# A change to a kernel

A Trainium2 kernel in raw Bass. Each change is traced through the code before it is run; then its result is given, and at the end why.

## The inputs

From the reference program:

~~~python
kernel_name = 'mk_early_fusion_d1_tok_img512_r4_c38b35'
~~~

The reference program's inputs, by name, type and shape:

~~~text
x: float32 [128, 3, 224, 224]
txt: float32 [128, 32, 128]
L0_tok_W: float32 [128, 2352]
L0_tok_b: float32 [128]
L0_tok_class_token: float32 [1, 128]
L0_tok_pos_embed: float32 [65, 128]
L0_attn_wq: complex64 [8, 16, 16]
L0_attn_wk: complex64 [8, 16, 16]
L0_attn_wv: complex64 [8, 16, 16]
L0_attn_w1: complex64 [128, 128]
L0_attn_w2: complex64 [128, 128]
L0_attn_gn_scale: float32 [128]
L0_attn_gn_bias: float32 [128]
L0_ffn_ln1_g: float32 [128]
L0_ffn_ln1_b: float32 [128]
L0_ffn_Wq: float32 [128, 128]
L0_ffn_bq: float32 [128]
L0_ffn_Wk: float32 [128, 128]
L0_ffn_bk: float32 [128]
L0_ffn_Wv: float32 [128, 128]
L0_ffn_bv: float32 [128]
L0_ffn_Wo: float32 [128, 128]
L0_ffn_bo: float32 [128]
L0_ffn_gate_W: float32 [128, 8]
L0_ffn_gate_b: float32 [8]
L0_ffn_W1: float32 [8, 128, 512]
L0_ffn_b1: float32 [8, 512]
L0_ffn_W2: float32 [8, 512, 128]
L0_ffn_b2: float32 [8, 128]
~~~

## The kernel

This version passes the check below. Parts that the changes do not touch are left out, as marked.

~~~python
from contextlib import ExitStack
import concourse.bass as bass
from concourse import mybir
import numpy as np
F32 = mybir.dt.float32
BF16 = mybir.dt.bfloat16
I32 = mybir.dt.int32
U32 = mybir.dt.uint32
ALU = mybir.AluOpType
ACT = mybir.ActivationFunctionType
AX = mybir.AxisListType
P = 128
B, CH, IMG, PATCH = 128, 3, 224, 28
NPATCH = (IMG // PATCH) ** 2
TXT = 32
S = 1 + NPATCH + TXT
H, DH = 8, 16
E, FF = 8, 512
G = 4
NG = B // G
N = G * S
NPG = G * NPATCH
IN_D = CH * PATCH * PATCH
KC = -(-IN_D // P)
KTAIL = IN_D - (KC - 1) * P
XP = [0, 6, 12, 18, KC]
FB = FF // P
HB = 48
ROW = 2 * P + 2
REG = B * S + P
SLOTS = 6
NT = -(-(B * S // P + E) // SLOTS) * SLOTS
PACK = FF + FB + P
NO_TOKEN = 1 << 20
EPS = 1e-5
def _pack(*fields):
    at, n = {}, 0
    for name, width in fields:
        at[name] = (n, width)
        n += width
    return at, n
CONST, CONST_W = _pack(
# ... lines 43 to 46 left out
WEIGHT, WEIGHT_W = _pack(
    ("wqr_t", P), ("wqi_t", P), ("wkr_t", P), ("wki_t", P), ("wvr_t", P), ("wvi_t", P),
    ("w1", P), ("w2", P), ("Wq", P), ("Wk", P), ("Wv", P), ("Wo_t", P), ("gate_W", E), ("gate_b", E))
COLUMN = ["tok_b", "cls", "gn_scale", "gn_bias", "ln1_g", "ln1_b", "bq", "bk", "bv", "bo"]
BANKS = {
# ... lines 52 to 58 left out
LAG = {"A": 0, "B": 1, "C": 2}
MIDDLE = [
# ... lines 61 to 65 left out
EARLY = 3
CHUNKS = {("A.scores", 0): (0, 1, 0, 1), ("A.scores", 1): (0, 1, 0, 1), ("A.scores", 2): (0, 1, 0, 1),
# ... lines 68 to 78 left out
BANK_OF = {use: bank for bank, uses in BANKS.items() for use in uses}
def fills(i, use):
    uses = BANKS[BANK_OF[use]]
    upto = uses[:uses.index(use) + 1]
    if not isinstance(i, int):
        return i * len(uses) + (len(upto) - sum(LAG[u[0]] for u in uses))
    before = sum(min(max(i - LAG[u[0]], 0), NG) for u in uses)
    return before + sum(0 <= i - LAG[u[0]] < NG for u in upto)
def later(i, stage):
    return not (isinstance(i, int) and i <= LAG[stage])
def fusion(nc, x_main, x_tail, w_main, w_tail, txt_t, pos_t, consts, weights, columns, token_no,
           exp_w1, exp_w2, no_token, out, rows, table):
    with ExitStack() as ctx:
        con = ctx.enter_context(nc.sbuf_tensor("con", [P, CONST_W], F32))
        w1e = ctx.enter_context(nc.sbuf_tensor("w1e", [P, E, PACK], F32))
        w2e = ctx.enter_context(nc.sbuf_tensor("w2e", [P, E, FB * P], F32))
        run = ctx.enter_context(nc.sbuf_tensor("run", [P, E], F32))
        blank = ctx.enter_context(nc.sbuf_tensor("blank", [P, ROW], F32))
        banks = {n: ctx.enter_context(nc.psum_tensor(f"bank_{n}", [P, 512], F32)) for n in BANKS}
        s_ew = ctx.enter_context(nc.semaphore("expert_weights_loaded"))
        s_scat = ctx.enter_context(nc.semaphore("rows_scattered"))
        s_blank = ctx.enter_context(nc.semaphore("blank_rows_written"))
        place_tokens(nc, banks, con, w1e, w2e, run, blank, s_ew, s_scat, s_blank,
                     x_main, x_tail, w_main, w_tail, txt_t, pos_t, consts, weights, columns, token_no,
                     exp_w1, exp_w2, no_token, rows)
        run_experts(nc, banks, con, w1e, w2e, run, blank, s_ew, s_scat, s_blank, rows, table, out)
def place_tokens(nc, banks, con, w1e, w2e, run, blank, s_ew, s_scat, s_blank,
                 x_main, x_tail, w_main, w_tail, txt_t, pos_t, consts, weights, columns, token_no,
                 exp_w1, exp_w2, no_token, rows):
    with ExitStack() as ctx:
        def sb(name, shape, dt=F32):
            return ctx.enter_context(nc.sbuf_tensor(name, shape, dt))
        def sem(name):
            return ctx.enter_context(nc.semaphore(name))
        def const(name, n=P):
            o, w = CONST[name]
            return con[0:n, o:o + w]
        def weight(name, n=P):
            o, w = WEIGHT[name]
            return wts[0:n, o:o + w]
        def column(name):
            k = COLUMN.index(name)
            return col[:, k:k + 1]
# ... lines 122 to 127 left out
        tokno = sb("tokno", [P, B], I32)
# ... lines 129 to 158 left out
        rden = sb("rden", [P, N])
        o2 = sb("o2", [P, N])
        z2 = sb("z2", [P, N])
        sqc = sb("sqc", [P, N])
        rsc = sb("rsc", [P, N])
        th = sb("th", [P, N])
        row_sb = sb("row_sb", [S, G, ROW])
        lg = sb("lg", [S, G, E])
        lmax = sb("lmax", [S, G])
        lexp = sb("lexp", [S, G, E])
        lsum = sb("lsum", [S, G])
        lidx = sb("lidx", [S, G, E])
        imin = sb("imin", [S, G])
        onehot = sb("onehot", [S, G + 1, E], BF16)
        place = sb("place", [S, G, E])
        placef = sb("placef", [S, G])
        placei = sb("placei", [S, G], I32)
        end_f = sb("end_f", [P, E])
        end_i = sb("end_i", [P, E], I32)
        filled = {n: sem(f"filled_{n}") for n in BANKS}
        drained = {n: sem(f"drained_{n}") for n in BANKS}
        s_x = [sem(f"x_loaded{k}") for k in range(4)]
        s_xused = [sem(f"x_used{k}") for k in range(4)]
# ... lines 182 to 195 left out
        def use(pe, i, name):
            n = fills(i, name) - 1
            if not (isinstance(n, int) and n == 0):
                pe.wait_ge(drained[BANK_OF[name]], n)
            return banks[BANK_OF[name]]
        def full(eng, i, name):
            eng.wait_ge(filled[BANK_OF[name]], fills(i, name))
            return banks[BANK_OF[name]]
        def read(eng, i, name):
            eng.wait_ge(drained[BANK_OF[name]], fills(i, name))
        def done(ins, name):
            ins.then_inc(filled[BANK_OF[name]], 1)
        def drain(ins, name):
            ins.then_inc(drained[BANK_OF[name]], 1)
        def bodies(eng, body):
            body(0, True, False, False)
            body(1, True, True, False)
            body(2, True, True, True)
            with eng.Fori(3, NG - 1) as i:
                body(i, True, True, True)
            body(NG - 1, True, True, True)
            body(NG, False, True, True)
            body(NG + 1, False, False, True)
        block = ctx.enter_context(nc.Block())
        @block.sync
        def _(sp):
            sp.dma_start(con[:], consts).then_inc(s_c, 16)
            sp.dma_start(wts[:], weights).then_inc(s_c, 16)
            sp.dma_start(col[:], columns).then_inc(s_c, 16)
            sp.dma_start(pos[:], pos_t).then_inc(s_c, 16)
            sp.dma_start(tokno[:], token_no).then_inc(s_c, 16)
            sp.dma_start(wtok[:, 0:KC - 1, :], w_main).then_inc(s_w, 16)
            sp.dma_start(wtok[0:KTAIL, KC - 1, :], w_tail).then_inc(s_w, 16)
            def load_x(i, k):
                if k < 3:
                    src = x_main[bass.ds(i, 1), :, XP[k]:XP[k + 1], :].rearrange("g p c n -> (g p) c n")
                    dst = x_sb[:, XP[k]:XP[k + 1], :]
                else:
                    src = x_tail[bass.ds(i, 1), :, :].rearrange("g p n -> (g p) n")
                    dst = x_sb[0:KTAIL, KC - 1, :]
                sp.dma_start(dst, src).then_inc(s_x[k], 16)
            for k in range(4):
                load_x(0, k)
            def load_txt(i):
                sp.dma_start(txt[:], txt_t[bass.ds(i, 1), :, :, :].rearrange("n p g t -> (n p) g t")).then_inc(s_txt, 16)
            load_txt(0)
            sp.dma_start(blank[:], no_token).then_inc(s_blankin, 16)
            sp.wait_ge(s_blankin, 16)
            sp.dma_start(rows[E * REG:E * REG + P, :], blank[:]).then_inc(s_blankin, 16)
            def load_group(i):
                for k in range(4):
                    sp.wait_ge(s_xused[k], i)
                    load_x(i, k)
                sp.wait_ge(s_txtin, i)
                load_txt(i)
            load_group(1)
            sp.dma_start(w1e[:], exp_w1).then_inc(s_ew, 16)
            sp.dma_start(w2e[:], exp_w2).then_inc(s_ew, 16)
            with sp.Fori(2, NG) as i:
                load_group(i)
        @block.tensor
        def _(pe):
            def embed(i, c0, c1):
                if c0 == 0 and later(i, "A"):
                    pe.wait_ge(drained["emb"], i)
                for c in range(c0, c1):
                    if c in XP:
                        pe.wait_ge(s_x[XP.index(c)], (i + 1) * 16)
                    k = P if c < KC - 1 else KTAIL
                    mm = pe.matmul(banks["emb"][:, 0:NPG], wtok[0:k, c, :], x_sb[0:k, c, :],
                                   start=(c == 0), stop=(c == KC - 1))
                    if c + 1 in XP:
                        mm.then_inc(s_xused[XP.index(c + 1) - 1], 1)
            def product(i, name, lhs, rhs):
                ps = use(pe, i, name)
                done(pe.matmul(ps[:, 0:N], lhs, rhs, start=True, stop=True), name)
# ... lines 272 to 279 left out
            pe.matmul(s1[:, P:2 * P], weight("wvi_t"), const("minus_center_head"), start=True, stop=True)
            pe.matmul(s2[:, 0:P], weight("Wo_t"), const("center"), start=True, stop=True).then_inc(s_mm, 1)
            pe.wait_ge(s_made, 1)
            pe.matmul(s2[:, P:P + 1], woc[:], column("bv"), start=True, stop=False)
            pe.matmul(s2[:, P:P + 1], const("center"), column("bo"), start=False, stop=True).then_inc(s_mm, 1)
            pe.wait_ge(s_zero, 1)
            pe.wait_ge(s_w, 32)
            embed(0, 0, KC)
            def a_scores(i, k, fill):
                for g in range(4):
                    name = f"A.scores{k}.{g}"
                    ps = use(pe, i, name)
                    pair = slice(32 * g, 32 * g + 32)
                    t = slice(k * S, (k + 1) * S)
                    done(pe.matmul(ps[0:S, 0:4 * S], xn[pair, t], qm[pair, :, t], start=True, stop=True), name)
                    fill(CHUNKS["A.scores", k][g])
# ... lines 296 to 313 left out
            def b_scores(i, k, fill):
                for g in range(4):
                    name = f"B.scores{k}.{g}"
                    ps = use(pe, i, name)
                    pair = slice(32 * g, 32 * g + 32)
                    for c in range(2):
                        t = slice((2 * k + c) * S, (2 * k + c + 1) * S)
                        mm = pe.matmul(ps[0:S, c * 2 * S:(c + 1) * 2 * S], q2[pair, t], k2[pair, :, t],
                                       start=True, stop=True)
                    done(mm, name)
                    fill(CHUNKS["B.scores", k][g])
            def b_probs_t(i, k, fill):
                for g in range(4):
                    name = f"B.probs_t{k}.{g}"
                    ps = use(pe, i, name)
                    pe.wait_ge(s_prob, (i - 1) * 8 + 4 * k + g + 1)
                    for j in range(4):
                        t = slice(j * S, (j + 1) * S)
                        mm = pe.transpose(ps[0:S, t], prob[:, k, g, t], const("ident")[0:S, 0:S])
                    done(mm, name)
                    fill(CHUNKS["B.probs_t", k][g])
# ... lines 335 to 359 left out
            def b_hrows(i, k, fill):
                ps = use(pe, i, "B.hrows")
                for c in range(4):
                    mm = pe.transpose(ps[0:S, c * P:(c + 1) * P], h1[:, c * S:(c + 1) * S], const("ident"))
                done(mm, "B.hrows")
            def c_rank(i, k, fill):
                ps = use(pe, i, "C.rank")
                pe.wait_ge(s_onehot, i - 1)
                pe.matmul(ps[:, 0:(G + 1) * E], before_b[:], onehot[:].rearrange("p g e -> p (g e)"),
                          start=True, stop=False, skip_group_check=True)
                for c in range(G):
                    mm = pe.matmul(ps[:, (c + 1) * E:(G + 1) * E].rearrange("p (g e) -> p g e", e=E), ones_b[:],
                                   onehot[:, c, :].unsqueeze(1).to_broadcast([S, G - c, E]),
                                   start=False, stop=(c == G - 1), skip_group_check=True)
                done(mm, "C.rank")
            def a_yvar(i, k, fill):
                pe.wait_ge(s_sqy, i + 1)
                product(i, "A.yvar", const("mean_head"), sqa[:])
            def a_out(i, k, fill):
                fill(KC)
                pe.wait_ge(s_yn, i + 1)
                product(i, "A.out", weight("w2"), yn[:])
            def b_wo(i, k, fill):
                read(pe, i, "B.o")
                product(i, "B.wo", woc[:], o2[:])
            def c_var2(i, k, fill):
                pe.wait_ge(s_sqc, i - 1)
                product(i, "C.var2", const("mean"), sqc[:])
            def b_v(i, k, fill):
                ps = use(pe, i, "B.v")
                for c in range(4):
                    mm = pe.matmul(ps[0:S, c * P:(c + 1) * P], x2[:, c * S:(c + 1) * S], weight("Wv"),
                                   start=True, stop=True)
                done(mm, "B.v")
            def a_gate(i, k, fill):
                product(i, "A.gate", weight("w1"), xn[:])
            def c_logits(i, k, fill):
                pe.wait_ge(s_th, i - 1)
                ps = use(pe, i, "C.logits")
                for c in range(4):
                    mm = pe.matmul(ps[0:S, c * E:(c + 1) * E], th[:, c * S:(c + 1) * S], weight("gate_W"),
                                   start=True, stop=True)
                done(mm, "C.logits")
                ps = use(pe, i, "C.trows")
                for c in range(4):
                    mm = pe.transpose(ps[0:S, c * P:(c + 1) * P], th[:, c * S:(c + 1) * S], const("ident"))
                done(mm, "C.trows")
            steps = {"C.var2": c_var2, "B.v": b_v, "A.gate": a_gate, "C.logits": c_logits,
                     "A.scores": a_scores, "A.mix": a_mix, "B.scores": b_scores, "B.probs_t": b_probs_t,
                     "B.mix": b_mix, "B.hrows": b_hrows, "C.rank": c_rank, "A.yvar": a_yvar, "A.out": a_out,
                     "B.wo": b_wo}
            def body(i, a, b, c):
                ahead = [0]
                def fill(n):
                    if a and not (isinstance(i, int) and i == NG - 1):
                        embed(i + 1, ahead[0], min(ahead[0] + n, KC))
                        ahead[0] = min(ahead[0] + n, KC)
                if b:
                    read(pe, i - 1, "A.out")
                    product(i, "B.center", const("center"), h1[:])
                if a:
                    pe.wait_ge(drained["emb"], i + 1)
                    pe.wait_ge(s_txtin, i + 1)
                    product(i, "A.center", const("center"), h0[:].rearrange("p g s -> p (g s)"))
                if b:
                    pe.wait_ge(s_sqb, i)
                    product(i, "B.var", const("mean"), sqb[:])
                if a:
                    pe.wait_ge(s_sqa, i + 1)
                    product(i, "A.var", const("mean"), sqa[:])
                fill(EARLY)
                if b:
                    read(pe, i, "B.center")
                    product(i, "B.q", weight("Wq"), x2[:])
                    product(i, "B.k", weight("Wk"), x2[:])
                if a:
                    read(pe, i, "A.center")
                    product(i, "A.qr", ar[:], xn[:])
                    product(i, "A.qi", ai[:], xn[:])
                if a:
                    for half in range(2):
                        ps = use(pe, i, f"A.v{half}")
                        for k in range(2):
                            t = (2 * half + k) * S
                            mm = pe.matmul(ps[0:S, k * 2 * P:(k + 1) * 2 * P], xn[:, t:t + S], vc[:],
                                           start=True, stop=True)
                        done(mm, f"A.v{half}")
                if a:
                    read(pe, i, "A.qr")
                    read(pe, i, "A.qi")
                if b:
                    read(pe, i, "B.q")
                    read(pe, i, "B.k")
                for step, k in MIDDLE:
                    if {"A": a, "B": b, "C": c}[step[0]]:
                        steps[step](i, k, fill)
            bodies(pe, body)
        @block.scalar
        def _(act):
# ... lines 459 to 468 left out
            act.copy(ai[:], banks["s0"][:, P:2 * P])
            act.copy(vc[:], banks["s1"][:, 0:2 * P])
            act.copy(woc[:], banks["s2"][:, 0:P]).then_inc(s_made, 1)
            act.wait_ge(s_mm, 2)
            act.copy(bo2[:], banks["s2"][:, P:P + 1]).then_inc(s_made, 1)
            act.wait_ge(s_made, 2)
            act.wait_ge(s_zero, 1)
            def square(i, name, dst, s):
                ps = full(act, i, name)
                act.activation(dst, ps[:, 0:N], ACT.Square).then_inc(s, 1)
            def rstd(i, n, name, dst, s_ln):
                ps = full(act, i, name)
                act.activation(dst, ps[:, 0:N], ACT.Ln, bias=const("eps")).then_inc(s_ln, 1)
                act.wait_ge(s_ln, n)
                drain(act.activation(dst, dst, ACT.Exp, scale=-0.5), name)
            def values(i, name, dst):
                ps = full(act, i, name)
                drain(act.copy(dst, ps[0:S, 0:512].rearrange("p (q e) -> p q e", e=DH)), name)
            def body(i, a, b, c):
                if b:
                    square(i, "B.center", sqb[:], s_sqb)
                if a:
                    square(i, "A.center", sqa[:], s_sqa)
                if c:
                    read(act, i - 1, "B.wo")
# ... lines 494 to 498 left out
                if b:
                    ps = full(act, i, "B.q")
                    drain(act.activation(q2[:], ps[:, 0:N], ACT.Identity, bias=bq4[:], scale=0.25), "B.q")
                if a:
                    ps = full(act, i, "A.qr")
# ... lines 504 to 509 left out
                for step, k in MIDDLE:
                    if step == "C.var2" and c:
                        rstd(i, i - 1, "C.var2", rsc[:], s_lnc)
                    if step == "B.v" and b:
                        values(i, "B.v", vp2[:].rearrange("p g q o e -> p (g q o) e")[:, :, 0:DH])
                    if step == "A.gate" and a:
                        ps = full(act, i, "A.gate")
                        act.activation(sig[:], ps[:, 0:N], ACT.Exp, scale=-1.0).then_inc(s_eg, 1)
                    if step == "C.logits":
                        if a:
                            act.wait_ge(s_eg1, i + 1)
                            act.activation(sig[:], sig[:], ACT.Ln).then_inc(s_lng, 1)
                            act.wait_ge(s_lng, i + 1)
                            act.activation(sig[:], sig[:], ACT.Exp, scale=-1.0).then_inc(s_sig, 1)
                        if c:
                            ps = full(act, i, "C.trows")
                            drain(act.copy(row_sb[:, :, 0:P], ps[0:S, 0:512].rearrange("p (c w) -> p c w", c=G)),
                                  "C.trows")
                    if step == "B.scores" and b:
                        for g in range(4):
                            read(act, i, f"B.scores{k}.{g}")
                            act.activation(prob[:, k, g, :], prob[:, k, g, :], ACT.Exp).then_inc(s_prob, 1)
                    if step == "A.mix" and k == 1 and c:
                        act.wait_ge(s_gl, i - 1)
                        act.activation(lexp[:], lg[:], ACT.Exp).then_inc(s_lexp, 1)
                    if step == "B.probs_t" and b:
                        for g in range(4):
                            name = f"B.probs_t{k}.{g}"
                            ps = full(act, i, name)
                            drain(act.copy(pt[:, k, g, :], ps[0:S, 0:4 * S]), name)
                    if step == "B.hrows" and b:
                        if c:
                            act.wait_ge(s_scat, 16 * G * (i - 1))
                        ps = full(act, i, "B.hrows")
                        drain(act.copy(row_sb[:, :, P:2 * P], ps[0:S, 0:512].rearrange("p (c w) -> p c w", c=G)),
                              "B.hrows")
                    if step == "A.mix" and k == 3 and a:
                        ps = full(act, i, "A.y")
                        act.activation(sqa[:], ps[:, 0:N], ACT.Square).then_inc(s_sqy, 1)
                    if step == "A.yvar" and a:
                        rstd(i, i + 1, "A.yvar", rsa[:], s_lny)
                    if step == "B.mix" and k == 1 and b:
                        ps = full(act, i, "B.den")
                        drain(act.activation(rden[:], ps[:, 0:N], ACT.Ln), "B.den")
                        read(act, i, "B.den")
                        act.activation(rden[:], rden[:], ACT.Exp, scale=-1.0).then_inc(s_rden, 1)
            bodies(act, body)
        @block.vector
        def _(dve):
# ... lines 559 to 561 left out
            dve.wait_ge(s_c, 80)
            dve.tensor_scalar(h0[:, :, 0], pos[:, 0:1].to_broadcast([P, G]), column("cls"), None, ALU.mult)
            dve.tensor_copy(run[:], const("run0")).then_inc(s_zero, 1)
            dve.wait_ge(s_zero, 1)
            dve.wait_ge(s_made, 2)
            def tokens(i):
                dve.wait_ge(s_xused[3], i + 1)
                drain(dve.scalar_tensor_tensor(
                    out=h0[:, :, 1:1 + NPATCH],
                    in0=banks["emb"][:, 0:NPG].rearrange("p (g n) -> p g n", g=G), scalar=column("tok_b"),
                    in1=pos[:, 1:1 + NPATCH].unsqueeze(1).to_broadcast([P, G, NPATCH]),
                    op0=ALU.add, op1=ALU.mult), "A.tokens")
            def body(i, a, b, c):
                m = i - 1
                if b:
                    read(dve, i, "B.var")
                    ps = full(dve, i, "B.center")
                    drain(dve.tensor_tensor(x2[:], ps[:, 0:N], rsb[:], ALU.mult), "B.center")
                if a:
                    read(dve, i, "A.var")
                    ps = full(dve, i, "A.center")
                    drain(dve.tensor_tensor(xn[:], ps[:, 0:N], rsa[:], ALU.mult), "A.center")
                if b:
                    ps = full(dve, i, "B.k")
                    dve.tensor_scalar(k2[:, 0, :], ps[:, 0:N], const("even"), bko[:, 0:1], ALU.mult, ALU.add)
                    drain(dve.tensor_scalar(k2[:, 1, :], ps[:, 0:N], const("odd"), bko[:, 1:2], ALU.mult,
                                            ALU.add), "B.k")
                if a:
                    ps = full(dve, i, "A.qi")
                    dve.tensor_scalar(qm[:, 1, :], ps[:, 0:N], const("even"), None, ALU.mult)
                    drain(dve.tensor_scalar(qm[:, 3, :], ps[:, 0:N], const("odd"), None, ALU.mult), "A.qi")
                for step, k in MIDDLE:
                    if step == "B.v" and c:
# ... lines 595 to 597 left out
                        dve.wait_ge(s_zn, i - 1)
                        dve.tensor_scalar(th[:], z2[:], column("ln1_b"), None, ALU.add).then_inc(s_th, 1)
                    if step == "A.gate" and a:
                        dve.wait_ge(s_eg, i + 1)
                        dve.tensor_scalar(sig[:], sig[:], 1e19, 1.0, ALU.min, ALU.add).then_inc(s_eg1, 1)
                    if step == "A.scores" and a:
# ... lines 604 to 610 left out
                        for g in range(4):
                            name = f"A.scores{k}.{g}"
                            ps = full(dve, i, name)
                            drain(dve.tensor_tensor(sm[:, k % 2, g, :], ps[0:S, 0:4 * S],
                                                    const("decay", S)[:, 4 * g * S:4 * (g + 1) * S], ALU.mult), name)
                    if step == "A.scores" and k == 2 and a:
                        dve.wait_ge(s_sig, i + 1)
                        ps = full(dve, i, "A.gate")
                        drain(dve.tensor_tensor(gate[:], ps[:, 0:N], sig[:], ALU.mult), "A.gate")
                    if step == "B.scores" and b:
                        for g in range(4):
                            name = f"B.scores{k}.{g}"
# ... lines 623 to 625 left out
                            dve.wait_ge(s_mx, m * 8 + 4 * k + g + 1)
                            drain(dve.tensor_tensor(
                                prob[:, k, g, :].rearrange("p (j t) -> p j t", j=4), ps,
                                mg.unsqueeze(2).to_broadcast([S, 4, S]), ALU.subtract), name)
                    if step == "A.mix" and k == 1 and c:
                        choose(i)
                    if step == "C.rank" and c:
                        place_rows(i)
                    if step == "A.yvar" and a:
                        read(dve, i, "A.yvar")
                        drain(dve.scalar_tensor_tensor(out=yn[:], in0=banks["x"][:, 0:N], scalar=column("gn_scale"),
                                                       in1=rsa[:], op0=ALU.mult, op1=ALU.mult), "A.y")
                        read(dve, i, "A.y")
                        dve.scalar_tensor_tensor(out=yn[:], in0=yn[:], scalar=column("gn_bias"), in1=gate[:],
                                                 op0=ALU.add, op1=ALU.mult).then_inc(s_yn, 1)
                    if step == "B.mix" and k == 1 and b:
                        dve.wait_ge(s_rden, i)
                        ps = full(dve, i, "B.o")
                        drain(dve.tensor_tensor(o2[:], ps[:, 0:N], rden[:], ALU.mult), "B.o")
                    if step == "A.out" and a:
                        if b:
                            full(dve, i, "B.hrows")
                        ps = full(dve, i, "A.out")
                        drain(dve.tensor_tensor(h1[:], ps[:, 0:N], h0[:].rearrange("p g s -> p (g s)"), ALU.add),
                              "A.out")
                        if not (isinstance(i, int) and i == NG - 1):
# ... lines 652 to 657 left out
            def step(m, ins, k):
                ins.then_inc(s_route, 1)
                dve.wait_ge(s_route, m * 9 + k)
            def over(ap):
                return ap.unsqueeze(2).to_broadcast([S, G, E])
            def by_expert(ap):
                return ap.rearrange("p (g e) -> p g e", g=G)
            def choose(i):
                m = i - 2
                ps = full(dve, i, "C.logits")
                drain(dve.tensor_tensor(lg[:], by_expert(ps[0:S, 0:G * E]),
                                        weight("gate_b", S).unsqueeze(1).to_broadcast([S, G, E]), ALU.add), "C.logits")
                read(dve, i, "C.logits")
                step(m, dve.tensor_reduce(lmax[:], lg[:], AX.X, ALU.max), 1)
                dve.tensor_tensor(lg[:], lg[:], over(lmax[:]), ALU.subtract).then_inc(s_gl, 1)
                dve.wait_ge(s_gl, m + 1)
                step(m, dve.tensor_scalar(lidx[:], lg[:], 0.0, -float(E), ALU.is_equal, ALU.mult), 2)
                step(m, dve.tensor_tensor(lidx[:], lidx[:], by_expert(const("expert8", S)), ALU.add), 3)
                step(m, dve.tensor_reduce(imin[:], lidx[:], AX.X, ALU.min), 4)
                dve.tensor_tensor(onehot[:, 0:G, :], by_expert(const("expert", S)), over(imin[:]),
                                  ALU.is_equal).then_inc(s_onehot, 1)
            def place_rows(i):
                m = i - 2
                if later(i, "C"):
                    dve.wait_ge(s_scat, 16 * G * m)
                dve.tensor_copy(row_sb[:].bitcast(I32)[:, :, 2 * P + 1], tokno[0:S, bass.ds(m * G, G)])
                dve.wait_ge(s_lexp, m + 1)
                step(m, dve.tensor_reduce(lsum[:], lexp[:], AX.X, ALU.add), 5)
                dve.reciprocal(row_sb[:, :, 2 * P], lsum[:])
                ps = full(dve, i, "C.rank")
                dve.wait_ge(s_onehot, m + 1)
                step(m, dve.tensor_tensor(place[:], by_expert(ps[0:S, 0:G * E]),
                                          run[0:S, :].unsqueeze(1).to_broadcast([S, G, E]), ALU.add), 6)
                drain(dve.tensor_tensor(run[:], run[:], ps[:, G * E:(G + 1) * E], ALU.add), "C.rank")
                step(m, dve.tensor_tensor(place[:], place[:], onehot[:, 0:G, :], ALU.mult), 7)
                step(m, dve.tensor_reduce(placef[:], place[:], AX.X, ALU.add), 8)
                step(m, dve.tensor_copy(placei[:], placef[:]), 9)
            tokens(0)
            bodies(dve, body)
            read(dve, NG + 1, "C.rank")
            dve.tensor_scalar(end_f[:], run[:], const("row"), None, ALU.add).then_inc(s_end, 1)
            dve.wait_ge(s_end, 1)
            dve.tensor_copy(end_i[:], end_f[:]).then_inc(s_end, 1)
        @block.gpsimd
        def _(pool):
            def text(i):
                pool.wait_ge(s_txt, (i + 1) * 16)
                pool.sem_inc(s_turn, 1)
                pool.tensor_copy(h0[:, :, 1 + NPATCH:S], txt[:]).then_inc(s_txtin, 1)
            def body(i, a, b, c):
                if c:
                    m = i - 2
                    pool.wait_ge(s_route, m * 9 + 9)
                    pool.sem_inc(s_turn, 1)
                    read(pool, i, "C.trows")
                    pool.sem_inc(s_turn, 1)
                    read(pool, i - 1, "B.hrows")
                    pool.sem_inc(s_turn, 1)
                    for c in range(G):
                        pool.indirect_dma_start(
                            out=rows[:, :], out_offset=bass.IndirectOffsetOnAxis(ap=placei[:, c:c + 1], axis=0),
                            in_=row_sb[:, c, :], in_offset=None).then_inc(s_scat, 16)
                if a and not (isinstance(i, int) and i == NG - 1):
                    read(pool, i, "A.out")
                    pool.sem_inc(s_turn, 1)
                    text(i + 1)
            text(0)
            bodies(pool, body)
            pool.wait_ge(s_end, 2)
            pool.wait_ge(s_blankin, 16)
            for e in range(E):
                pool.indirect_dma_start(
                    out=rows[:, :], out_offset=bass.IndirectOffsetOnAxis(ap=end_i[:, e:e + 1], axis=0),
                    in_=blank[:], in_offset=None).then_inc(s_blank, 16)
            pool.wait_ge(s_blankin, 32)
            pool.wait_ge(s_blank, 16 * E)
            pool.wait_ge(s_scat, 16 * B)
            pool.wait_ge(s_ew, 32)
def run_experts(nc, banks, con, w1e, w2e, run, blank, s_ew, s_scat, s_blank, rows, table, out):
    with ExitStack() as ctx:
        def sb(name, shape, dt=F32):
            return ctx.enter_context(nc.sbuf_tensor(name, shape, dt))
        def sem(name):
            return ctx.enter_context(nc.semaphore(name))
        def const(name, n=P):
            o, w = CONST[name]
            return con[0:n, o:o + w]
        cnt_f = sb("cnt_f", [P, E])
        cnt_i = sb("cnt_i", [P, E], I32)
        tiles = sb("tiles", [P, E])
        last = sb("last", [P, E])
# ... lines 749 to 770 left out
        LAST = NT // SLOTS - 1
        block = ctx.enter_context(nc.Block())
        @block.sync
        def _(sp):
            sp.wait_ge(s_tab, 13)
            sp.dma_start(table, tab_i[0:NT, :]).then_inc(s_tabd, 16)
            sp.wait_ge(s_tabd, 16)
            sp.dma_start(tab[:, 0:NT, :], table.rearrange("(o j) w -> o j w", o=1)).then_inc(s_tabin, 16)
            sp.wait_ge(s_tabin, 16)
            def load(n, s):
                if later(n, "A"):
                    sp.wait_ge(s_yo, SLOTS * n + s + 1 - SLOTS)
                first = sp.value_load(tab[0:1, bass.ds(SLOTS * n + s, 1), 0], min_val=0, max_val=E * REG)
                sp.dma_start(row[:, s, :], rows[bass.ds(first, P), :]).then_inc(s_row[s], 16)
            for s in range(SLOTS):
                load(0, s)
            with sp.Fori(1, LAST + 1) as n:
                for s in range(SLOTS):
                    load(n, s)
            for s in range(SLOTS):
                sp.wait_ge(s_out[s], 16 * (LAST + 1))
        def steps(eng, step, ahead):
            def four(n, last=False):
                for s in range(SLOTS):
                    step(n, s, [not last or s + k < SLOTS for k in range(ahead + 1)])
            four(0)
            four(1)
            with eng.Fori(2, LAST) as n:
                four(n)
            four(LAST, True)
        def after(n, s, k):
            return n + (s + k) // SLOTS, (s + k) % SLOTS
        @block.tensor
        def _(pe):
            pe.wait_ge(s_tabin, 16)
            def tile_t(n, s):
                pe.wait_ge(s_row[s], 16 * (n + 1))
                pe.transpose(banks[bank_t[s % 2]][:, 0:P], row[:, s, 0:P], const("ident")).then_inc(s_tp, 1)
            def hidden(n, s):
                j = SLOTS * n + s
                pe.wait_ge(s_in, 2 * (j + 1))
                for f in range(FB):
                    mm = pe.matmul(banks[bank_h[s % 2]][:, f * P:(f + 1) * P], w1b[:, s, f * P:(f + 1) * P],
                                   t_t[:, s, :], start=True, stop=True)
                mm.then_inc(s_m1, 1)
            def output(n, s, e):
                j = SLOTS * n + s
                if not (isinstance(n, int) and n == 0 and s < 2):
                    pe.wait_ge(s_y, j - 1)
                w = w2e[:, bass.ds(e, 1), :].rearrange("p o f -> p (o f)")
                for f in range(FB):
                    pe.wait_ge(s_gelu, FB * j + f + 1)
                    mm = pe.matmul(banks[bank_o[s % 2]][:, 0:P], hid[:, s, f, :], w[:, f * P:(f + 1) * P],
                                   start=(f == 0), stop=(f == FB - 1))
                mm.then_inc(s_m2, 1)
            def step(n, s, more):
                e = pe.value_load(tab[0:1, bass.ds(SLOTS * n + s, 1), 1], min_val=0, max_val=E - 1)
                if more[2]:
                    tile_t(*after(n, s, 2))
                if more[1]:
                    hidden(*after(n, s, 1))
                output(n, s, e)
            tile_t(0, 0)
            tile_t(0, 1)
            hidden(0, 0)
            steps(pe, step, 2)
        @block.scalar
        def _(act):
            act.preload_act_table(ACT.Gelu_apprx_tanh)
            def step(n, s, more):
                act.wait_ge(s_m1, SLOTS * n + s + 1)
                for f in range(FB):
                    act.activation(hid[:, s, f, :], banks[bank_h[s % 2]][:, f * P:(f + 1) * P], ACT.Gelu_apprx_tanh,
                                   bias=w1b[:, s, FF + f:FF + f + 1]).then_inc(s_gelu, 1)
            steps(act, step, 0)
        @block.vector
        def _(dve):
            count = [0]
            def step(ins):
                count[0] += 1
                ins.then_inc(s_tab, 1)
                dve.wait_ge(s_tab, count[0])
            step(dve.tensor_tensor(cnt_f[:], run[:], const("run0"), ALU.subtract))
            step(dve.tensor_scalar(cnt_i[:], cnt_f[:], float(P - 1), None, ALU.add))
            step(dve.tensor_scalar(cnt_i[:], cnt_i[:], 7, None, ALU.arith_shift_right))
            step(dve.tensor_copy(tiles[:], cnt_i[:]))
            step(dve.tensor_tensor_scan(last[:], const("ones")[:, 0:E], tiles[:], 0.0, ALU.mult, ALU.add))
            step(dve.tensor_tensor(from_[:], last[:], tiles[:], ALU.subtract))
            step(dve.tensor_scalar(past[:], last[:], const("row"), None, ALU.is_le))
            dve.tensor_reduce(tcol[:, 0:1], past[:], AX.X, ALU.add)
            step(dve.tensor_scalar(mine[:], from_[:], const("row"), None, ALU.is_le))
            dve.tensor_tensor(mine[:], mine[:], past[:], ALU.subtract)
            dve.tensor_scalar(from_[:], from_[:], const("row"), -float(P), ALU.subtract, ALU.mult)
            step(dve.tensor_scalar(tcol[:, 2:3], tcol[:, 0:1], float(E), float(E * REG), ALU.is_equal, ALU.mult))
            step(dve.tensor_tensor(first_row[:], from_[:], const("run0"), ALU.add))
            step(dve.tensor_tensor(first_row[:], first_row[:], mine[:], ALU.mult))
            step(dve.tensor_reduce(tcol[:, 1:2], first_row[:], AX.X, ALU.add))
            dve.tensor_scalar(tab_i[:, 1:2], tcol[:, 0:1], float(E - 1), None, ALU.min)
            step(dve.tensor_tensor(tab_i[:, 0:1], tcol[:, 1:2], tcol[:, 2:3], ALU.add))
            assert count[0] == 13
            dve.wait_ge(s_tabin, 16)
            def tile_in(n, s):
                e = dve.value_load(tab[0:1, bass.ds(SLOTS * n + s, 1), 1], min_val=0, max_val=E - 1)
                dve.wait_ge(s_tp, SLOTS * n + s + 1)
                dve.tensor_copy(t_t[:, s, :], banks[bank_t[s % 2]][:, 0:P]).then_inc(s_in, 1)
                dve.tensor_copy(w1b[:, s, :],
                                w1e[:, bass.ds(e, 1), :].rearrange("p o f -> p (o f)")).then_inc(s_in, 1)
            def result(n, s):
                j = SLOTS * n + s
                dve.wait_ge(s_m2, j + 1)
                dve.tensor_tensor(y[:, s, :], banks[bank_o[s % 2]][:, 0:P], w1b[:, s, FF + FB:], ALU.add).then_inc(s_y, 1)
                if later(n, "A"):
                    dve.wait_ge(s_out[s], 16 * n)
                dve.wait_ge(s_row[s], 16 * (n + 1))
                dve.tensor_copy(tok[:, s, :], row[:, s, 2 * P + 1:2 * P + 2].bitcast(I32))
                dve.wait_ge(s_y, j + 1)
                dve.scalar_tensor_tensor(out=yo[:, s, :], in0=y[:, s, :], scalar=row[:, s, 2 * P:2 * P + 1],
                                         in1=row[:, s, P:2 * P], op0=ALU.mult, op1=ALU.add).then_inc(s_yo, 1)
            def step(n, s, more):
                if more[2]:
                    tile_in(*after(n, s, 2))
                if s or not isinstance(n, int) or n:
                    result(*after(n, s, -1))
            tile_in(0, 0)
            tile_in(0, 1)
            steps(dve, step, 2)
            result(LAST, SLOTS - 1)
        @block.gpsimd
        def _(pool):
            with pool.Fori(0, LAST + 1) as n:
                for s in range(SLOTS):
                    pool.wait_ge(s_yo, SLOTS * n + s + 1)
                    pool.sem_inc(s_turn, 1)
                    pool.indirect_dma_start(out=out, out_offset=bass.IndirectOffsetOnAxis(ap=tok[:, s, :], axis=0),
                                            in_=yo[:, s, :], in_offset=None, bounds_check=B * S - 1,
                                            oob_is_err=False).then_inc(s_out[s], 16)
def kernel(x, txt, L0_tok_W, L0_tok_b, L0_tok_class_token, L0_tok_pos_embed, L0_attn_wq, L0_attn_wk, L0_attn_wv,
           L0_attn_w1, L0_attn_w2, L0_attn_gn_scale, L0_attn_gn_bias, L0_ffn_ln1_g, L0_ffn_ln1_b, L0_ffn_Wq,
# ... lines 909 to 924 left out
    def put(name, a):
        o, w = CONST[name]
        c[:a.shape[0], o:o + w] = a
# ... lines 928 to 946 left out
    odd = (np.arange(P) // DH % 2)[:, None]
# ... lines 948 to 950 left out
    put("expert", np.tile(np.arange(E), (P, G)))
    put("expert8", np.tile(np.arange(E) + E, (P, G)))
    put("run0", np.tile(np.arange(E) * REG, (P, 1)))
# ... lines 954 to 958 left out
    def lay(name, a):
        o, n = WEIGHT[name]
        w[:, o:o + n] = a
    def plane(a, k):
        a = np.ascontiguousarray(a)
        return a.view(f).reshape(a.shape + (2,))[..., k]
# ... lines 965 to 979 left out
        L0_ffn_bq, L0_ffn_bk, L0_ffn_bv, L0_ffn_bo)], axis=1))
# ... lines 981 to 987 left out
    for name, a in (("x_main", x_main), ("x_tail", x_tail), ("w_main", w_main), ("w_tail", w_tail), ("txt_t", txt_t),
# ... lines 989 to 991 left out
        args.append(nc.dram_tensor(f"in_{name}", a.shape, mybir.dt.from_np(a.dtype), kind="ExternalInput").ap())
    out = nc.dram_tensor("out_tokens", (B * S, P), F32, kind="ExternalOutput").ap()
    rows = nc.dram_tensor("expert_rows", (E * REG + P, ROW), F32, kind="Internal").ap()
    table = nc.dram_tensor("tile_table", (NT, 2), I32, kind="Internal").ap()
# ... lines 996 to 999 left out
~~~

## The check

Each version is built for the chip and then run in the instruction-level simulator with its race detector on. The run must end, and the outputs must be finite and agree with the reference within bounds. A version can fail by a data race, a semaphore race, a deadlock, NaN or inf, wrong values, a read of memory that it has not written, or a refusal by the build. The simulator fills memory that was never written with NaN and refuses most reads of bytes that still belong to an earlier tile.

## Change 1, to the kernel above

~~~diff
--- before.py
+++ after.py
@@ -96,7 +96,7 @@
         blank = ctx.enter_context(nc.sbuf_tensor("blank", [P, ROW], F32))
         banks = {n: ctx.enter_context(nc.psum_tensor(f"bank_{n}", [P, 512], F32)) for n in BANKS}
         s_ew = ctx.enter_context(nc.semaphore("expert_weights_loaded"))
-        s_scat = ctx.enter_context(nc.semaphore("rows_scattered"))
+        s_scat = [ctx.enter_context(nc.semaphore(f"rows_scattered{k}")) for k in range(2)]
         s_blank = ctx.enter_context(nc.semaphore("blank_rows_written"))
         place_tokens(nc, banks, con, w1e, w2e, run, blank, s_ew, s_scat, s_blank,
                      x_main, x_tail, w_main, w_tail, txt_t, pos_t, consts, weights, columns, token_no,
@@ -162,7 +162,7 @@
         sqc = sb("sqc", [P, N])
         rsc = sb("rsc", [P, N])
         th = sb("th", [P, N])
-        row_sb = sb("row_sb", [S, G, ROW])
+        row_sb = sb("row_sb", [S, 2, G, ROW])
         lg = sb("lg", [S, G, E])
         lmax = sb("lmax", [S, G])
         lexp = sb("lexp", [S, G, E])
@@ -172,7 +172,7 @@
         onehot = sb("onehot", [S, G + 1, E], BF16)
         place = sb("place", [S, G, E])
         placef = sb("placef", [S, G])
-        placei = sb("placei", [S, G], I32)
+        placei = sb("placei", [S, 2, G], I32)
         end_f = sb("end_f", [P, E])
         end_i = sb("end_i", [P, E], I32)
         filled = {n: sem(f"filled_{n}") for n in BANKS}
@@ -208,14 +208,15 @@
         def drain(ins, name):
             ins.then_inc(drained[BANK_OF[name]], 1)
         def bodies(eng, body):
-            body(0, True, False, False)
-            body(1, True, True, False)
-            body(2, True, True, True)
-            with eng.Fori(3, NG - 1) as i:
-                body(i, True, True, True)
-            body(NG - 1, True, True, True)
-            body(NG, False, True, True)
-            body(NG + 1, False, False, True)
+            body(0, 0, True, False, False)
+            body(0, 1, True, True, False)
+            body(1, 0, True, True, True)
+            with eng.Fori(1, NG // 2 - 1) as lap:
+                body(lap, 1, True, True, True)
+                body(lap + 1, 0, True, True, True)
+            body(NG // 2 - 1, 1, True, True, True)
+            body(NG // 2, 0, False, True, True)
+            body(NG // 2, 1, False, False, True)
         block = ctx.enter_context(nc.Block())
         @block.sync
         def _(sp):
@@ -408,7 +409,8 @@
                      "A.scores": a_scores, "A.mix": a_mix, "B.scores": b_scores, "B.probs_t": b_probs_t,
                      "B.mix": b_mix, "B.hrows": b_hrows, "C.rank": c_rank, "A.yvar": a_yvar, "A.out": a_out,
                      "B.wo": b_wo}
-            def body(i, a, b, c):
+            def body(lap, odd, a, b, c):
+                i = 2 * lap + odd
                 ahead = [0]
                 def fill(n):
                     if a and not (isinstance(i, int) and i == NG - 1):
@@ -484,7 +486,8 @@
             def values(i, name, dst):
                 ps = full(act, i, name)
                 drain(act.copy(dst, ps[0:S, 0:512].rearrange("p (q e) -> p q e", e=DH)), name)
-            def body(i, a, b, c):
+            def body(lap, odd, a, b, c):
+                i = 2 * lap + odd
                 if b:
                     square(i, "B.center", sqb[:], s_sqb)
                 if a:
@@ -523,7 +526,7 @@
                             act.activation(sig[:], sig[:], ACT.Exp, scale=-1.0).then_inc(s_sig, 1)
                         if c:
                             ps = full(act, i, "C.trows")
-                            drain(act.copy(row_sb[:, :, 0:P], ps[0:S, 0:512].rearrange("p (c w) -> p c w", c=G)),
+                            drain(act.copy(row_sb[:, odd, :, 0:P], ps[0:S, 0:512].rearrange("p (c w) -> p c w", c=G)),
                                   "C.trows")
                     if step == "B.scores" and b:
                         for g in range(4):
@@ -538,10 +541,10 @@
                             ps = full(act, i, name)
                             drain(act.copy(pt[:, k, g, :], ps[0:S, 0:4 * S]), name)
                     if step == "B.hrows" and b:
-                        if c:
-                            act.wait_ge(s_scat, 16 * G * (i - 1))
+                        if not (isinstance(i, int) and i < 3):
+                            act.wait_ge(s_scat[1 - odd], 16 * G * (lap - 1 + odd))
                         ps = full(act, i, "B.hrows")
-                        drain(act.copy(row_sb[:, :, P:2 * P], ps[0:S, 0:512].rearrange("p (c w) -> p c w", c=G)),
+                        drain(act.copy(row_sb[:, 1 - odd, :, P:2 * P], ps[0:S, 0:512].rearrange("p (c w) -> p c w", c=G)),
                               "B.hrows")
                     if step == "A.mix" and k == 3 and a:
                         ps = full(act, i, "A.y")
@@ -571,7 +574,8 @@
                     in0=banks["emb"][:, 0:NPG].rearrange("p (g n) -> p g n", g=G), scalar=column("tok_b"),
                     in1=pos[:, 1:1 + NPATCH].unsqueeze(1).to_broadcast([P, G, NPATCH]),
                     op0=ALU.add, op1=ALU.mult), "A.tokens")
-            def body(i, a, b, c):
+            def body(lap, odd, a, b, c):
+                i = 2 * lap + odd
                 m = i - 1
                 if b:
                     read(dve, i, "B.var")
@@ -630,7 +634,7 @@
                     if step == "A.mix" and k == 1 and c:
                         choose(i)
                     if step == "C.rank" and c:
-                        place_rows(i)
+                        place_rows(i, lap, odd)
                     if step == "A.yvar" and a:
                         read(dve, i, "A.yvar")
                         drain(dve.scalar_tensor_tensor(out=yn[:], in0=banks["x"][:, 0:N], scalar=column("gn_scale"),
@@ -676,14 +680,14 @@
                 step(m, dve.tensor_reduce(imin[:], lidx[:], AX.X, ALU.min), 4)
                 dve.tensor_tensor(onehot[:, 0:G, :], by_expert(const("expert", S)), over(imin[:]),
                                   ALU.is_equal).then_inc(s_onehot, 1)
-            def place_rows(i):
+            def place_rows(i, lap, odd):
                 m = i - 2
-                if later(i, "C"):
-                    dve.wait_ge(s_scat, 16 * G * m)
-                dve.tensor_copy(row_sb[:].bitcast(I32)[:, :, 2 * P + 1], tokno[0:S, bass.ds(m * G, G)])
+                if not (isinstance(i, int) and i < 4):
+                    dve.wait_ge(s_scat[odd], 16 * G * (lap - 1))
+                dve.tensor_copy(row_sb[:].bitcast(I32)[:, odd, :, 2 * P + 1], tokno[0:S, bass.ds(m * G, G)])
                 dve.wait_ge(s_lexp, m + 1)
                 step(m, dve.tensor_reduce(lsum[:], lexp[:], AX.X, ALU.add), 5)
-                dve.reciprocal(row_sb[:, :, 2 * P], lsum[:])
+                dve.reciprocal(row_sb[:, odd, :, 2 * P], lsum[:])
                 ps = full(dve, i, "C.rank")
                 dve.wait_ge(s_onehot, m + 1)
                 step(m, dve.tensor_tensor(place[:], by_expert(ps[0:S, 0:G * E]),
@@ -691,7 +695,7 @@
                 drain(dve.tensor_tensor(run[:], run[:], ps[:, G * E:(G + 1) * E], ALU.add), "C.rank")
                 step(m, dve.tensor_tensor(place[:], place[:], onehot[:, 0:G, :], ALU.mult), 7)
                 step(m, dve.tensor_reduce(placef[:], place[:], AX.X, ALU.add), 8)
-                step(m, dve.tensor_copy(placei[:], placef[:]), 9)
+                step(m, dve.tensor_copy(placei[:, odd, :], placef[:]), 9)
             tokens(0)
             bodies(dve, body)
             read(dve, NG + 1, "C.rank")
@@ -704,7 +708,8 @@
                 pool.wait_ge(s_txt, (i + 1) * 16)
                 pool.sem_inc(s_turn, 1)
                 pool.tensor_copy(h0[:, :, 1 + NPATCH:S], txt[:]).then_inc(s_txtin, 1)
-            def body(i, a, b, c):
+            def body(lap, odd, a, b, c):
+                i = 2 * lap + odd
                 if c:
                     m = i - 2
                     pool.wait_ge(s_route, m * 9 + 9)
@@ -713,10 +718,10 @@
                     pool.sem_inc(s_turn, 1)
                     read(pool, i - 1, "B.hrows")
                     pool.sem_inc(s_turn, 1)
-                    for c in range(G):
+                    for k in range(G):
                         pool.indirect_dma_start(
-                            out=rows[:, :], out_offset=bass.IndirectOffsetOnAxis(ap=placei[:, c:c + 1], axis=0),
-                            in_=row_sb[:, c, :], in_offset=None).then_inc(s_scat, 16)
+                            out=rows[:, :], out_offset=bass.IndirectOffsetOnAxis(ap=placei[:, odd, k:k + 1], axis=0),
+                            in_=row_sb[:, odd, k, :], in_offset=None).then_inc(s_scat[odd], 16)
                 if a and not (isinstance(i, int) and i == NG - 1):
                     read(pool, i, "A.out")
                     pool.sem_inc(s_turn, 1)
@@ -731,7 +736,8 @@
                     in_=blank[:], in_offset=None).then_inc(s_blank, 16)
             pool.wait_ge(s_blankin, 32)
             pool.wait_ge(s_blank, 16 * E)
-            pool.wait_ge(s_scat, 16 * B)
+            for k in range(2):
+                pool.wait_ge(s_scat[k], 16 * B // 2)
             pool.wait_ge(s_ew, 32)
 def run_experts(nc, banks, con, w1e, w2e, run, blank, s_ew, s_scat, s_blank, rows, table, out):
     with ExitStack() as ctx:
~~~

### Trace

1. Hunks in order.
   - `s_scat` becomes two semaphores.
   - `row_sb` becomes `[S, 2, G, ROW]`.
   - `placei` becomes `[S, 2, G]`.
   - `bodies` runs two trips per loop pass and hands over `(lap, odd)`.
   - The PE, ACT, DVE and Pool bodies derive `i = 2 * lap + odd`.
   - ACT's `C.trows` copy goes to half `odd`. Its `B.hrows` copy goes to half `1 - odd`, with a new wait.
   - `place_rows` takes `lap, odd`, waits on `s_scat[odd]`, and writes the token number, the reciprocal and `placei` in half `odd`.
   - Pool scatters from half `odd` and increments `s_scat[odd]`; its loop variable is now `k`.
   - The final wait covers both semaphores.

2. Trip numbering. S = 1 + 64 + 32 = 97, G = 4, NG = 32. The peeled trips give i = 0, 1, 2. `Fori(1, NG // 2 - 1)` runs lap 1..14: lap 1 gives i = 3 and 4, lap 7 gives 15 and 16, lap 14 gives 29 and 30. The tail gives 31, 32, 33 with flags (a,b,c) = all, then b and c, then c only. Every old trip appears once, in order, with its old flags.

3. Does the symbolic `fills` still hold? Its closed form `i * len(uses) + ...` needs 2 <= i <= NG - 1. The loop covers 3..30, the same range as before. The guards testing `isinstance(i, int)` see integers for 0, 1, 2, 31, 32, 33 only, also as before. PSUM wait values are therefore unchanged.

4. Does each group's row land in one half? Group m is scattered at trip m + 2, half `odd` of that trip, which is m's parity. ACT writes columns 0:P at trip m + 2 in half `odd`, and columns P:2P at trip m + 1 in half `1 - odd`. DVE writes columns 2P and 2P+1 and `placei` at trip m + 2 in half `odd`. For m = 0: hrows at i = 1 into half 0, trows and place at i = 2 into half 0, scatter at i = 2 from half 0. All 258 columns have a writer. Pool still waits for `m * 9 + 9`, for `read(pool, i, "C.trows")` and for `read(pool, i - 1, "B.hrows")`, matching the three writers.

5. ACT's `B.hrows` wait. At trip i it overwrites the half last scattered at i - 1. For odd i = 2·lap + 1, scatters on `s_scat[0]` ran at 2, 4, ..., 2·lap, so lap of them; the wait is 64·lap. For even i = 2·lap, scatters on `s_scat[1]` ran at 3, ..., 2·lap - 1, so lap - 1; the wait is 64·(lap - 1). Checks: i = 3 waits 64, i = 4 waits 64, i = 16 waits 448 for seven scatters, i = 32 waits 960 for fifteen. Trips 1 and 2 skip it, and neither half has then been scattered before.

6. The `C.trows` copy has no wait of its own. Does it overwrite a row still being read? At trip i it writes the half scattered at i - 2. ACT in trip i - 1 already executed the `B.hrows` wait for exactly that scatter, in its own earlier program order. For i = 33, trip 32 has b set and waits 960 on `s_scat[1]`, which covers the scatter of trip 31. Closed.

7. DVE's `place_rows` wait. Scatters on `s_scat[odd]` before trip i number lap - 1 for both parities, and the wait is `16 * G * (lap - 1)`. i = 4 waits 64, i = 16 waits 448, i = 33 waits 960. At i = 3 the looped wait is for 0, which is already met, and half 1 has no earlier scatter. `placei` in that half is protected by the same wait, since it is written later in `place_rows`.

8. Semaphore race: can a later scatter fill an unfinished count? The Trainium skill's DMA page warns that two DMAs in flight sharing a semaphore can satisfy a partial wait. Here, scatter i on `s_scat[odd]` issues only after `s_route` reaches the ninth step, hence after DVE's full wait for scatter i - 2. The four DMAs inside a group share the semaphore, but every wait asks for the whole group's 64. For ACT, the next increment after the counted scatter needs `B.hrows` drained by the copy behind that wait. The two groups now allowed in flight together, i - 1 and i, increment different semaphores.

9. Do overlapping groups conflict in `rows`? Each token has its own place: rank within the group plus `run`, which `C.rank` advances by the group total. Destinations of groups are disjoint. Four scatters per group already ran unordered on the same tensor, and final blank rows begin past each expert's end.

10. The removed stronger wait also ordered ACT behind scatter i. What leaned on it?
   - `lexp` is rewritten by ACT at i + 1 after `s_gl`, which `choose(i + 1)` raises after DVE waited for step 5 of trip i.
   - `lg` is rewritten after DVE waited for `s_lexp`.
   - `rsc` is rewritten after ACT's earlier `full(act, i, "C.trows")`; PE reached that after `s_th`, which follows `s_zn`.
   - `pt` and `vp2` are rewritten after a fill that PE produces behind its older matmul reads, and the skill's TensorE page has matmuls complete in program order.
   - For DVE, `onehot` follows `full(dve, i, "C.rank")` of the previous trip.
   - The code around `sqc` and `z2` is partly left out; the printed waits there do not use `s_scat`.

11. Ending and deadlock. Even scatters 2..32 and odd scatters 3..33 are sixteen each, 1024 increments, equal to `16 * B // 2`. Each new ACT or DVE wait targets an older scatter than the one it replaces, so no cycle arises: scatter i - 1 needs only trip i - 1 and earlier work.

12. Operands. `row_sb[:, odd, :, 0:P]` is [97, 4, 128], the shape of the PSUM view. `[:, odd, :, 2 * P + 1]` is [97, 4], equal to the `tokno` slice. `placei[:, odd, k:k + 1]` is [97, 1], and the source row is [97, 258]. Partitions stay in dim 0. Growth is 4128 + 16 bytes per partition; the total cannot be formed because allocations are left out. One semaphore is added.

13. Forecast: no fault found. The riskiest access is ACT's unguarded `C.trows` write, closed by `act.wait_ge(s_scat[1 - odd], 16 * G * (lap - 1 + odd))` one trip earlier. Remaining doubt lies in unseen space and in builder handling of the doubled loop. A pass is expected.

Verdict before the run: it passes the check (chance of passing: 88 in 100).

### Result

The version passed the check. It also gave the right result on a Trainium2 chip.

## Why change 1 passed

A near version failed with a semaphore race:

~~~text
SemaphoreRace: Activation (I-2747) waits for semaphore $101 rows_scattered >= 64, which can be met by Pool (I-4168) (incremented it to 16), Pool (I-4171) (incremented it to 32), Pool (I-4174) (incremented it to 48), Pool (I-4177) (incremented it to 64) and also by Pool (I-4212) (incremented it to 80), Pool (I-4215) (incremented it to 96), Pool (I-4218) (incremented it to 112), Pool (I-4221) (incremented it to 128): on hardware the wait may pass after either.
~~~

From that version to this one (the hunks that bear on the fault; 7 others are left out):

~~~diff
--- before.py
+++ after.py
@@ -97,5 +97,5 @@
         banks = {n: ctx.enter_context(nc.psum_tensor(f"bank_{n}", [P, 512], F32)) for n in BANKS}
         s_ew = ctx.enter_context(nc.semaphore("expert_weights_loaded"))
-        s_scat = ctx.enter_context(nc.semaphore("rows_scattered"))
+        s_scat = [ctx.enter_context(nc.semaphore(f"rows_scattered{k}")) for k in range(2)]
         s_blank = ctx.enter_context(nc.semaphore("blank_rows_written"))
         place_tokens(nc, banks, con, w1e, w2e, run, blank, s_ew, s_scat, s_blank,
@@ -541,5 +543,5 @@
                     if step == "B.hrows" and b:
                         if not (isinstance(i, int) and i < 3):
-                            act.wait_ge(s_scat, 16 * G * (i - 2))
+                            act.wait_ge(s_scat[1 - odd], 16 * G * (lap - 1 + odd))
                         ps = full(act, i, "B.hrows")
                         drain(act.copy(row_sb[:, 1 - odd, :, P:2 * P], ps[0:S, 0:512].rearrange("p (c w) -> p c w", c=G)),
@@ -678,8 +681,8 @@
                 dve.tensor_tensor(onehot[:, 0:G, :], by_expert(const("expert", S)), over(imin[:]),
                                   ALU.is_equal).then_inc(s_onehot, 1)
-            def place_rows(i, odd):
+            def place_rows(i, lap, odd):
                 m = i - 2
                 if not (isinstance(i, int) and i < 4):
-                    dve.wait_ge(s_scat, 16 * G * (i - 3))
+                    dve.wait_ge(s_scat[odd], 16 * G * (lap - 1))
                 dve.tensor_copy(row_sb[:].bitcast(I32)[:, odd, :, 2 * P + 1], tokno[0:S, bass.ds(m * G, G)])
                 dve.wait_ge(s_lexp, m + 1)
@@ -718,5 +722,5 @@
                         pool.indirect_dma_start(
                             out=rows[:, :], out_offset=bass.IndirectOffsetOnAxis(ap=placei[:, odd, k:k + 1], axis=0),
-                            in_=row_sb[:, odd, k, :], in_offset=None).then_inc(s_scat, 16)
+                            in_=row_sb[:, odd, k, :], in_offset=None).then_inc(s_scat[odd], 16)
                 if a and not (isinstance(i, int) and i == NG - 1):
                     read(pool, i, "A.out")
~~~

The weak point is ACT's `B.hrows` wait. With two halves, ACT at trip i waits only for scatter i - 1, while Pool may already issue scatter i from the other half.

In the near version both scatters increment one `s_scat`, and ACT waits for `16 * G * (i - 2)`. The threshold 64 in the message matches i = 3. Increments 16 to 64 (I-4168 to I-4177) are then likely scatter 2, and 80 to 128 (I-4212 to I-4221) scatter 3; the message names no trip. Scatter 3 needs `read(pool, i - 1, "B.hrows")`, the drain of trip 2. It also needs the `C.trows` copy of trip 3 and the ninth `s_route` step; `MIDDLE`, which orders these against `B.hrows`, is left out, but the message shows that they do not hold it behind ACT's wait of trip 3.

The rule comes from the message (different increments can meet the wait) and from the Trainium skill's DMA page: DMAs in flight on one semaphore can fill a count before the earlier one has landed.

Here `act.wait_ge(s_scat[1 - odd], 16 * G * (lap - 1 + odd))` waits on the other parity's semaphore. After scatter i - 1, its next increment is scatter i + 1, which needs the `B.hrows` drain of trip i, made by the copy behind this wait. DVE's `s_scat[odd]` wait precedes the `placei` write and the ninth `s_route` step that release scatter i.

The trace in hindsight. The forecast was right. Step 8 decided it: it cites the shared-semaphore hazard, then shows that the next increment on each semaphore sits behind both the ACT and the DVE wait. Steps 5 and 7 supply counts that recompute: 64 at i = 3 and i = 4 for ACT, 448 at i = 16, 960 at i = 32 for ACT and at i = 33 for DVE.



Step 10 rested partly on left-out lines: the mix code that reads `pt` and `vp2`, and the code around `sqc` and `z2`. The pass settles, for the build and this check, the space doubt of step 12 and the builder's handling of the doubled loop.

To carry over. When a DMA source buffer is doubled so that two groups of scatters may be in flight, check for each partial wait whether the next group's increments on that same semaphore are ordered behind the wait or behind the increments that the wait counts.
